# A change to a kernel

A Trainium2 kernel in raw Bass. Each change is traced through the code before it is run; then its result is given, and at the end why.

## The inputs

The reference program's inputs, by name, type and shape:

~~~text
L0_attn_x: float32 [4, 512, 128]
L0_attn_W_state: float32 [128, 128]
L0_attn_b_state: float32 [128]
L0_attn_W_gate: float32 [128, 128]
L0_attn_b_gate: float32 [128]
L0_ffn_ln1_w: float32 [128]
L0_ffn_ln1_b: float32 [128]
L0_ffn_in_proj_w: float32 [384, 128]
L0_ffn_in_proj_b: float32 [384]
L0_ffn_out_proj_w: float32 [128, 128]
L0_ffn_out_proj_b: float32 [128]
L0_ffn_ln2_w: float32 [128]
L0_ffn_ln2_b: float32 [128]
L0_ffn_router_w: float32 [8, 128]
L0_ffn_w1: float32 [8, 128, 256]
L0_ffn_w2: float32 [8, 256, 128]
L1_attn_w_qkv: float32 [128, 3072]
L1_attn_b_qkv: float32 [3072]
L1_attn_w_out: float32 [1024, 128]
L1_attn_b_out: float32 [128]
L1_ffn_Wp1: float32 [128, 128]
L1_ffn_bp1: float32 [128]
L1_ffn_Wp2: float32 [128, 8]
L1_ffn_bp2: float32 [8]
L1_ffn_W1: float32 [8, 128, 256]
L1_ffn_b1: float32 [8, 256]
L1_ffn_W2: float32 [8, 256, 128]
L1_ffn_b2: float32 [8, 128]
L1_ffn_Wo: float32 [128, 128]
L1_ffn_bo: float32 [128]
~~~

## The kernel

This version passes the check below. Parts that the changes do not touch are left out, as marked.

~~~python
from contextlib import ExitStack
import numpy as np
import concourse.bass as bass
from concourse import mybir
ALU = mybir.AluOpType
ACT = mybir.ActivationFunctionType
F32 = mybir.dt.float32
I32 = mybir.dt.int32
X = mybir.AxisListType.X
P = 128
B, T, D = 4, 512, 128
CH = T // P
BD = B * D
H0, HD0 = 16, 8
E = 8
F = 256
FT = F // P
H1, HD1 = 16, 64
PAIRS = H1 // 2
UNIT = 256
UNITS = B * T // UNIT
TB = P // H1
KB = UNIT // TB
MB = KB // 4
OB = MB // 2
# ... lines 26 to 43 stand in the diff
        def sb(name, *shape, dt=F32):
            return ctx.enter_context(nc.sbuf_tensor(name, list(shape), dt))
        def sem(name):
            return ctx.enter_context(nc.semaphore(name))
        bank = [ctx.enter_context(nc.psum_tensor(f"bank{i}", [P, 512], F32)) for i in range(8)]
        ident = sb("ident", P, P)
        w_state = sb("w_state", P, D)
        w_gate = sb("w_gate", P, D)
        w_in = sb("w_in", P, 3 * D)
        w_op = sb("w_op", P, D)
        w_router = sb("w_router", P, E)
        w1 = sb("w1", P, E * F)
        w2 = sb("w2", P, E, FT, D)
        cols0 = sb("cols0", P, 5)
        rows0 = sb("rows0", P, 5 * D)
# ... lines 59 to 72 left out
        exps = sb("exps", P, B)
        def over(tensor, shape, first=0):
            flat = tensor[:]
            while len(flat.shape) > 2:
                flat = flat.rearrange("p a b c -> p a (b c)" if len(flat.shape) == 4 else "p a b -> p (a b)")
            names = "abcd"[:len(shape)]
            flat = flat[:, first:first + int(np.prod(shape))]
            return flat.rearrange(f"p ({' '.join(names)}) -> p {' '.join(names)}", **dict(zip(names, shape)))
        x_tok = sb("x_tok", P, CH, B, D)
        xn_tok = sb("xn_tok", P, CH, B, D)
        xnT = sb("xnT", P, CH, B, P)
# ... lines 84 to 93 stand in the diff
        qkv = heads_words[:, 0:CH * B * 3 * D].rearrange("p (c b n) -> p c b n", c=CH, b=B)
        prod = heads_words[:, CH * B * 3 * D:].rearrange("p (c s n) -> p c s n", c=CH, s=10)
        sc = sb("sc", P, CH, B, B, H0)
        mx0 = sb("mx0", P, CH, B, H0)
        rs0 = sb("rs0", P, CH, B, H0)
        sums_words = sb("sums_words", P, 2 * CH * BD)
        att = sums_words[:, 0:CH * BD].rearrange("p (c b d) -> p c b d", c=CH, b=B)
        attT = over(heads_words, (CH, B, P))
        tz = attT
        tg = over(heads_words, (CH, B, D), CH * BD)
        mix = tg
        hg = over(heads_words, (4, BD), 2 * CH * BD)
        xnb = sums_words[:, CH * BD:].rearrange("p (c b d) -> p c b d", c=CH, b=B)
        x1 = sb("x1", P, CH, B, D)
        h2T = hnT
        lg = sb("lg", P, CH * B, E)
# ... lines 110 to 115 left out
        xn2_tok = over(xnT, (CH, B, D))
        xn2T = sb("xn2T", P, UNITS + 1, UNIT)
# ... lines 118 to 128 left out
        d_early = sem("early_weights_loaded")
# ... lines 130 to 132 left out
        d_out = sem("output_stored")
        ident_zero = sem("ident_zeroed")
        consts = sem("constants_ready")
# ... lines 136 to 142 stand in the diff
        chain_state = sem("chain_state")
        qk_prod = sem("qk_products_ready")
        sc_ready = sem("scores_centred")
        pe_ready = sem("attention_exp_ready")
        prob_ready = sem("attention_probs_ready")
        pv_prod = sem("pv_products_ready")
        att_ready = sem("attention_ready")
        xnb_ready = sem("xn_plus_bias_ready")
        lg_ready = sem("logits_centred")
        ex_ready = sem("router_exp_ready")
        tg_ready = sem("gate_tanh_ready")
        hm_ready = sem("expert_hidden_ready")
        hg_ready = sem("expert_gelu_ready")
        y_ready = sem("expert_out_ready")
        y_free = sem("expert_out_read")
        z_ready = sem("block_sum_ready")
        tz_ready = sem("block_tanh_ready")
        sT_ready = sem("state_turned")
        sT_free = sem("state_turned_read")
        xn2T_ready = sem("xn2_turned")
        xn2T_done = sem("xn2T_written")
# ... lines 164 to 189 left out
        S, TR, O, PR = bank[0:2], bank[2:4], [bank[4], bank[7]], [bank[5], bank[6], bank[4], bank[7]]
# ... lines 191 to 222 left out
        def copy_of(n, half, h):
            src = O[n % 2][half * HD1:(half + 1) * HD1, :].rearrange("p (k t q h) -> p k t q h", k=4, t=TB, h=2)
            dst = onT[h * HD1:(h + 1) * HD1, n * 64:(n + 1) * 64, :].rearrange("p (k j t) q -> p k j (t q)", k=4, j=2)
# ... lines 226 to 232 stand in the diff
            for c in range(CH):
                sp.dma_start(x_tok[:, c], xs[:, c]).then_inc(d_x[c], 16)
                if c == 0:
                    early = [(w_state[:], "w_state"), (cols0[:], "cols0"), (w_in[:], "w_in"),
                             (rows0[:], "rows0"), (w_op[:], "w_op"), (w_router[:], "w_router"),
                             (w_gate[:], "w_gate")]
                    for dst, name in early:
                        sp.dma_start(dst, ins[name]).then_inc(d_early, 16)
# ... lines 241 to 293 left out
        N_EARLY, N_MOE, N_LATE = 7 * 16, 2 * 16, 12 * 16
        @block.gpsimd
        def _(gp):
            nc.gpsimd.memset(ident[:], 0.0).then_inc(ident_zero, 1)
            nc.gpsimd.memset(exps[:], -0.5).then_inc(consts, 1)
            gp.wait_ge(ident_zero, 1)
            nc.gpsimd.affine_select(out=ident[:], in_=ident[:], compare_op=ALU.not_equal, fill=1.0, base=0,
                                    pattern=[[-1, P]], channel_multiplier=1).then_inc(consts, 1)
            nc.gpsimd.memset(zero_state[:], 0.0).then_inc(consts, 1)
            for e in range(E):
# ... lines 304 to 326 stand in the diff
                    q = qkv[:, c, s:s + 1, 0:D].broadcast_to([P, s + 1, D])
# ... lines 328 to 339 stand in the diff
                    for u in range(s + 1):
                        prb = sc[:, c, s, u, :].unsqueeze(2).broadcast_to([P, H0, HD0])
                        dst = att[:, c, 0, :] if s == 0 else prod[:, c, n, :]
                        ins_ = nc.gpsimd.tensor_tensor(
                            dst.rearrange("p (h d) -> p h d", h=H0), prb,
# ... lines 345 to 356 stand in the diff
                    xnb2[:, c], xn2_tok[:, c], rows1[:, D:2 * D].unsqueeze(1).broadcast_to([P, B, D]),
                    ALU.add).then_inc(xnb2_ready, 1)
            def positions_of(chunk):
                nc.gpsimd.tensor_tensor(posb[:], chunk.broadcast_to([P, PAIRS, P]),
                                        bqk[:, 1, :].unsqueeze(2).broadcast_to([P, PAIRS, P]),
                                        ALU.add).then_inc(posb_ready, 1)
# ... lines 363 to 383 left out
        def _(pe):
            def fill(use):
                n = MISC_AT[use]
                if n >= MISC_BANKS:
                    pe.wait_ge(misc_free, n - MISC_BANKS + 1)
                return misc_bank(use)
            def turn(dst, src):
# ... lines 391 to 443 stand in the diff
                              h2T[:, c].rearrange("p b t -> p (b t)"), start=True, stop=True).then_inc(hm_ready, 1)
            def mix_out(i):
                e = i % E
                pe.wait_ge(hg_ready, FT * (i + 1))
# ... lines 448 to 454 left out
                mm.then_inc(y_ready, 1)
            def turn_state(c):
                pe.wait_ge(chain_state, (c + 1) * P)
                if c:
# ... lines 459 to 465 stand in the diff
            hidden(0)
            for i in range(CH * E):
                if i + 1 < CH * E:
                    hidden(i + 1)
# ... lines 470 to 476 stand in the diff
            pe.wait_ge(xn2T_done, CH)
            pe.wait_ge(y_free, CH * E)
            pe.wait_ge(d_late, N_LATE)
            xn2T_cb = xn2T[:, 0:UNITS, :].rearrange("p u t -> p (u t)").rearrange("p (c b t) -> p c b t", c=CH, b=B)
            pe.matmul(bank[2][:, 0:B], w_p1[:], xn2T_cb[:, CH - 1, :, P - 1], start=True, stop=True).then_inc(p1_ready, 1)
# ... lines 482 to 590 left out
                        attention_out(u, 1)
            values(UNITS - 1, last=True)
            for b in range(2):
# ... lines 594 to 627 stand in the diff
            def q_copy(u):
                for quad in range(4):
# ... lines 630 to 677 left out
        def _(dve):
            count = [0]
            def own(ins_):
                count[0] += 1
                ins_.then_inc(vec, 1)
                return count[0]
# ... lines 684 to 688 left out
            def variance(ln, c, done):
                dve.wait_ge(vec, done)
                nc.vector.tensor_scalar(var[:, ln, c, :], mv[:, ln, c, :, 1], EPS, None, ALU.add).then_inc(var_ready, 1)
            def read(use):
                dve.wait_ge(misc_ready, MISC_AT[use] + 1)
                return misc_bank(use)
            def flat(t):
                return t.rearrange("p b t -> p (b t)")
# ... lines 697 to 891 stand in the diff
                for i in range(CH * E):
                    c, e = divmod(i, E)
                    yield from until(MOE_STEP + MOE_PERIOD * i + MOE_LAG)
                    dve.wait_ge(y_ready, i + 1)
                    for b in range(B):
                        if e:
                            dve.wait_ge(vec, last[b])
                        ins_ = nc.vector.scalar_tensor_tensor(
                            out=x1[:, c, b, :], in0=bank[5 + i % 2][:, b * D:(b + 1) * D],
# ... lines 901 to 941 stand in the diff
                    dve.wait_ge(posb_ready, u + 1)
                for h in range(2):
                    rows = slice(h * HD1, (h + 1) * HD1)
# ... lines 945 to 1085 left out
    own = np.zeros((HD1, TB, H1), np.float32)
    own[np.arange(TB), np.arange(TB)] = 1.0
# ... lines 1088 to 1133 left out
~~~

## The check

Each version is built for the chip and then run in the instruction-level simulator with its race detector on. The run must end, and the outputs must be finite and agree with the reference within bounds. A version can fail by a data race, a semaphore race, a deadlock, NaN or inf, wrong values, a read of memory that it has not written, or a refusal by the build. The simulator fills memory that was never written with NaN and refuses most reads of bytes that still belong to an earlier tile. The race detector takes semaphore waits and drains, with what follows from them, as order. Queue order serves between TensorE's matmuls and transposes, except in the row-tile case below; on another engine it does not order a compute instruction's write after an earlier compute instruction's read, whatever the distance. It also counts as data races, when nothing orders them, two engines on one PSUM bank and 32-partition quadrant, reads included; two matmuls from different row tiles of one tiling mode into one bank and quadrant; and two Pool instructions in which different Q7 cores both read or both write the same 16 partitions, the cores being counted from each operand's start partition. A wait on an engine's compute instruction covers its earlier compute instructions. Most reads of SBUF or PSUM bytes last written under another tensor's name are refused, padding included.

## Change 1, to the kernel above

~~~diff
--- before.py
+++ after.py
@@ -26,18 +26,26 @@
 EPS = 1e-5
 NEG = -3.0e38
 MASKED = -1.0e30
-ATT_EXP_STEP = 88
-ROUTER_EXP_STEP = 198
-GATE_TANH_STEP = 160
-MOE_STEP = 200
+XNT_STEP = (0, 13, 19, 26)
+PX_STEP = (0, 19, 25, 32)
+ATT_EXP_STEP = (44, 58, 76, 92)
+ATTT_STEP = (84, 105, 123, 136)
+H2T_STEP = (114, 127, 141, 153)
+ROUTER_EXP_STEP = 160
+MOE_STEP = 166
 MOE_PERIOD = 9
+GATE_TANH_STEP = [MOE_STEP + MOE_PERIOD * c + 1 for c in range(CH)]
 MOE_LAG = 12
+FREE_US = 0.3
+COPY_BANKS = 2
+COPIES = ([(kind, c) for c in range(CH) for kind in ("xnT", "px")]
+          + [("attT", 0), ("attT", 1), ("h2T", 0), ("attT", 2), ("h2T", 1), ("attT", 3), ("h2T", 2), ("h2T", 3)])
+COPY_AT = {use: n for n, use in enumerate(COPIES)}
 MISC_BANKS = 4
-MISC = ([("xnT", 0, 0), ("px", 0, 0)]
-        + [(kind, c, 0) for c in range(1, CH) for kind in ("xnT", "px")]
-        + [("hnT", c, 0) for c in range(CH)]
-        + [("qkv", c, b) for c in range(CH) for b in range(B)]
-        + [(kind, c, 0) for kind in ("attT", "gate", "proj", "h2T", "router") for c in range(CH)])
+MISC = ([("bias", 0, 0)] + [("qkv", 0, b) for b in range(B)] + [("qkv", 1, b) for b in range(B)]
+        + [("qkv", 2, b) for b in range(B)] + [("qkv", 3, b) for b in range(B)]
+        + [("proj", 0, 0), ("proj", 1, 0), ("proj", 2, 0), ("router", 0, 0), ("proj", 3, 0), ("router", 1, 0),
+           ("gate", 0, 0), ("gate", 1, 0), ("router", 2, 0), ("gate", 2, 0), ("gate", 3, 0), ("router", 3, 0)])
 MISC_AT = {use: n for n, use in enumerate(MISC)}
 def build(nc, ins, out):
     with ExitStack() as ctx:
@@ -84,10 +92,12 @@
         px = sb("px", P, CH, B, P)
         state = sb("state", P, CH, B, P)
         zero_state = sb("zero_state", P, B)
-        stats = sb("stats", P, 4, CH, B, 6)
-        mv = sb("mv", P, 4, CH, B, 2)
-        var = sb("var", P, 4, CH, B)
-        rstd = sb("rstd", P, 4, CH, B)
+        stats = sb("stats", P, 3, CH, B, 6)
+        mv = sb("mv", P, 3, CH, B, 2)
+        var = sb("var", P, 3, CH, B)
+        rstd = sb("rstd", P, 3, CH, B)
+        again = sb("again", P, CH, B)
+        ln1_b = sb("ln1_b", P, P)
         z_tok = sb("z_tok", P, CH, B, D)
         hnT = sb("hnT", P, CH, B, P)
         heads_words = sb("heads_words", P, CH * B * 3 * D + CH * 10 * D)
@@ -136,7 +146,13 @@
         vec = sem("vector_step")
         pool = sem("pool_step")
         var_ready = sem("variance_ready")
+        rstd_ready = sem("deviation_ready")
+        again_ready = sem("second_norm_ready")
+        ln1_b_ready = sem("ln1_shift_spread")
+        w_in_ready = sem("w_in_scaled")
         normed = sem("tokens_normed")
+        copy_ready = sem("copy_psum_ready")
+        copied = sem("copy_psum_read")
         misc_ready = sem("misc_psum_ready")
         misc_free = sem("misc_psum_free")
         chain_sum = sem("chain_sum")
@@ -226,7 +242,9 @@
             return dst[:, :, half, :], src[:, :, :, :, h].rearrange("p k t q -> p k (t q)")
         block = ctx.enter_context(nc.Block())
         def misc_bank(use):
-            return bank[1 + MISC_AT[use] % MISC_BANKS]
+            return bank[3 + MISC_AT[use] % MISC_BANKS]
+        def copy_bank(use):
+            return bank[1 + COPY_AT[use] % COPY_BANKS]
         @block.sync
         def _(sp):
             xs = ins["x"].rearrange("b (c p) d -> p c b d", p=P)
@@ -304,23 +322,28 @@
                 nc.gpsimd.memset(falling[:, e:e + 1], float(E - e)).then_inc(consts, 1)
             gp.wait_ge(consts, 3)
             steps = [0]
-            def norm(ln, c, src, dst):
+            def own(ins_):
+                steps[0] += 1
+                ins_.then_inc(pool, 1)
+                gp.wait_ge(pool, steps[0])
+            def deviation(ln, c):
                 gp.wait_ge(var_ready, ln * CH + c + 1)
-                nc.gpsimd.tensor_tensor(rstd[:, ln, c, :], var[:, ln, c, :], exps[:], ALU.pow).then_inc(pool, 1)
-                steps[0] += 1
-                gp.wait_ge(pool, steps[0])
-                for b in range(B):
-                    nc.gpsimd.tensor_scalar(dst[:, c, b, :], src[:, c, b, :], mv[:, ln, c, b, 0:1],
-                                            rstd[:, ln, c, b:b + 1], ALU.subtract, ALU.mult).then_inc(normed, 1)
+                nc.gpsimd.tensor_tensor(rstd[:, ln, c, :], var[:, ln, c, :], exps[:], ALU.pow).then_inc(rstd_ready, 1)
+            def second_norm(c):
+                gp.wait_ge(rstd_ready, c + 1)
+                own(nc.gpsimd.tensor_tensor(again[:, c, :], mv[:, 0, c, :, 1], rstd[:, 0, c, :], ALU.mult))
+                own(nc.gpsimd.tensor_tensor(again[:, c, :], again[:, c, :], rstd[:, 0, c, :], ALU.mult))
+                own(nc.gpsimd.tensor_scalar(again[:, c, :], again[:, c, :], EPS, None, ALU.add))
+                nc.gpsimd.tensor_tensor(again[:, c, :], again[:, c, :], exps[:], ALU.pow).then_inc(again_ready, 1)
             for c in range(CH):
-                norm(0, c, x_tok, xn_tok)
+                deviation(0, c)
                 if c == 0:
+                    gp.wait_ge(d_early, N_EARLY)
+                    nc.gpsimd.tensor_copy(ln1_b[:], cols0[:, 2:3].broadcast_to([P, P])).then_inc(ln1_b_ready, 1)
                     nc.gpsimd.memset(sc[:], MASKED).then_inc(consts, 1)
             for c in range(CH):
-                if c == 0:
-                    gp.wait_ge(normed, B * CH)
-                norm(1, c, xn_tok, z_tok)
-            for c in range(CH):
+                second_norm(c)
+            def qk_products(c):
                 gp.wait_ge(misc_free, MISC_AT[("qkv", c, B - 1)] + 1)
                 n = 0
                 for s in range(B):
@@ -328,12 +351,7 @@
                     ins_ = nc.gpsimd.tensor_tensor(prod[:, c, n:n + s + 1, :], q, qkv[:, c, 0:s + 1, D:2 * D], ALU.mult)
                     n += s + 1
                 ins_.then_inc(qk_prod, 1)
-            for c in range(CH):
-                gp.wait_ge(normed, 2 * B * CH)
-                nc.gpsimd.tensor_tensor(
-                    xnb[:, c], xn_tok[:, c], rows0[:, 3 * D:4 * D].unsqueeze(1).broadcast_to([P, B, D]),
-                    ALU.add).then_inc(xnb_ready, 1)
-            for c in range(CH):
+            def pv_products(c):
                 gp.wait_ge(prob_ready, c + 1)
                 n = 0
                 for s in range(B):
@@ -345,12 +363,31 @@
                             qkv[:, c, u, 2 * D:3 * D].rearrange("p (h d) -> p h d", h=H0), ALU.mult)
                         n += 1
                 ins_.then_inc(pv_prod, 1)
-            for c in range(CH):
-                norm(2, c, x1, z_tok)
+            def plus_bias(c):
+                gp.wait_ge(normed, CH)
+                nc.gpsimd.tensor_tensor(
+                    xnb[:, c], xn_tok[:, c], rows0[:, 3 * D:4 * D].unsqueeze(1).broadcast_to([P, B, D]),
+                    ALU.add).then_inc(xnb_ready, 1)
+            qk_products(0)
+            qk_products(1)
+            pv_products(0)
+            qk_products(2)
+            plus_bias(0)
+            pv_products(1)
+            qk_products(3)
+            plus_bias(1)
+            pv_products(2)
+            deviation(1, 0)
+            plus_bias(2)
+            pv_products(3)
+            deviation(1, 1)
+            plus_bias(3)
+            deviation(1, 2)
+            deviation(1, 3)
             nc.gpsimd.memset(xn2T[:, UNITS, :], 0.0).then_inc(empty_unit, 1)
             for c in range(CH):
-                norm(3, c, x_tok, xn2_tok)
-                gp.wait_ge(normed, (3 * CH + c + 1) * B)
+                deviation(2, c)
+                gp.wait_ge(normed, 2 * CH + c + 1)
                 if c == 0:
                     gp.wait_ge(bc_done, 1)
                 nc.gpsimd.tensor_tensor(
@@ -391,53 +428,84 @@
                 for b in range(B):
                     mm = pe.transpose(dst[:, b * P:(b + 1) * P], src[:, b, :], ident[:])
                 return mm
+            def fill_copy(use):
+                n = COPY_AT[use]
+                if n >= COPY_BANKS:
+                    pe.wait_ge(copied, n - COPY_BANKS + 1)
+                return copy_bank(use)
             def turn_xn(c):
-                pe.wait_ge(normed, B * (c + 1))
-                turn(fill(("xnT", c, 0)), xn_tok[:, c]).then_inc(misc_ready, 1)
+                pe.wait_ge(normed, c + 1)
+                turn(fill_copy(("xnT", c)), xn_tok[:, c]).then_inc(copy_ready, 1)
             def proj_px(c):
-                dst = fill(("px", c, 0))
-                pe.wait_ge(misc_free, MISC_AT[("xnT", c, 0)] + 1)
+                dst = fill_copy(("px", c))
+                pe.wait_ge(copied, COPY_AT[("xnT", c)] + 1)
                 pe.matmul(dst[:], w_state[:], xnT[:, c].rearrange("p b t -> p (b t)"),
-                          start=True, stop=True).then_inc(misc_ready, 1)
-            pe.wait_ge(consts, 11)
-            pe.wait_ge(d_early, N_EARLY)
-            for c in range(CH):
-                turn_xn(c)
-                proj_px(c)
-            for c in range(CH):
-                pe.wait_ge(normed, B * (CH + c + 1))
-                turn(fill(("hnT", c, 0)), z_tok[:, c]).then_inc(misc_ready, 1)
-            for c in range(CH):
-                pe.wait_ge(misc_free, MISC_AT[("hnT", c, 0)] + 1)
-                for b in range(B):
-                    pe.matmul(fill(("qkv", c, b))[:, 0:3 * D], hnT[:, c, b, :], w_in[:],
-                              start=True, stop=True).then_inc(misc_ready, 1)
-            for c in range(CH):
-                pe.wait_ge(att_ready, c + 1)
-                turn(fill(("attT", c, 0)), att[:, c]).then_inc(misc_ready, 1)
+                          start=True, stop=True).then_inc(copy_ready, 1)
             def per_token(use, lhs, rhs, n):
                 dst = fill(use)
                 for b in range(B):
                     mm = pe.matmul(dst[:, b * n:(b + 1) * n], lhs[:, b, :], rhs, start=(b == 0), stop=(b == B - 1),
                                    skip_group_check=True)
                 mm.then_inc(misc_ready, 1)
+            def heads(c):
+                for b in range(B):
+                    pe.matmul(fill(("qkv", c, b))[:, 0:3 * D], xnT[:, c, b, :], w_in[:],
+                              start=True, stop=True).then_inc(misc_ready, 1)
+            def turn_att(c):
+                pe.wait_ge(att_ready, c + 1)
+                turn(fill_copy(("attT", c)), att[:, c]).then_inc(copy_ready, 1)
+            def gate(c):
+                per_token(("gate", c, 0), xnT[:, c], w_gate[:], D)
+            def proj(c):
+                pe.wait_ge(copied, COPY_AT[("attT", c)] + 1)
+                per_token(("proj", c, 0), attT[:, c], w_op[:], D)
+            def turn_h2(c):
+                pe.wait_ge(normed, CH + c + 1)
+                turn(fill_copy(("h2T", c)), z_tok[:, c]).then_inc(copy_ready, 1)
+            def router(c):
+                pe.wait_ge(copied, COPY_AT[("h2T", c)] + 1)
+                per_token(("router", c, 0), h2T[:, c], w_router[:], E)
+            pe.wait_ge(consts, 11)
+            pe.wait_ge(d_early, N_EARLY)
             for c in range(CH):
-                per_token(("gate", c, 0), xnT[:, c], w_gate[:], D)
-            for c in range(CH):
-                pe.wait_ge(misc_free, MISC_AT[("attT", c, 0)] + 1)
-                per_token(("proj", c, 0), attT[:, c], w_op[:], D)
-            for c in range(CH):
-                pe.wait_ge(normed, B * (2 * CH + c + 1))
-                turn(fill(("h2T", c, 0)), z_tok[:, c]).then_inc(misc_ready, 1)
-            for c in range(CH):
-                pe.wait_ge(misc_free, MISC_AT[("h2T", c, 0)] + 1)
-                per_token(("router", c, 0), h2T[:, c], w_router[:], E)
+                turn_xn(c)
+                proj_px(c)
+                if c == 0:
+                    pe.wait_ge(ln1_b_ready, 1)
+                    pe.matmul(fill(("bias", 0, 0))[:, 0:3 * D], ln1_b[:], w_in[:], start=True,
+                              stop=True).then_inc(misc_ready, 1)
+            pe.wait_ge(w_in_ready, 1)
+            heads(0)
+            heads(1)
+            heads(2)
+            heads(3)
+            turn_att(0)
+            proj(0)
+            turn_att(1)
+            proj(1)
+            turn_h2(0)
+            turn_att(2)
+            proj(2)
+            router(0)
+            turn_h2(1)
+            turn_att(3)
+            proj(3)
+            router(1)
+            turn_h2(2)
+            gate(0)
+            gate(1)
+            router(2)
+            turn_h2(3)
+            gate(2)
+            gate(3)
+            router(3)
             def hidden(i):
                 c, e = divmod(i, E)
                 for f in range(FT):
                     n = FT * i + f
                     if n < 4:
                         pe.wait_ge(misc_free, len(MISC))
+                        pe.wait_ge(copied, len(COPIES))
                     else:
                         pe.wait_ge(hg_ready, n - 3)
                     pe.matmul(bank[1 + n % 4][:], w1[:, (e * F + f * P):(e * F + (f + 1) * P)],
@@ -459,7 +527,7 @@
                     pe.wait_ge(xn2T_done, c)
                 turn(bank[7], state[:, c]).then_inc(sT_ready, 1)
             def turn_xn2(c):
-                pe.wait_ge(normed, B * (3 * CH + c + 1))
+                pe.wait_ge(normed, 2 * CH + c + 1)
                 pe.wait_ge(sT_free, c + 1)
                 turn(bank[7], xn2_tok[:, c]).then_inc(xn2T_ready, 1)
             pe.wait_ge(d_moe, N_MOE)
@@ -470,7 +538,7 @@
                 mix_out(i)
                 if i >= E and i % E == 1:
                     turn_state(i // E - 1)
-                if i >= E and i % E == 5:
+                if i >= E and i % E == 7:
                     turn_xn2(i // E - 1)
             turn_state(CH - 1)
             turn_xn2(CH - 1)
@@ -594,34 +662,70 @@
                 attention_out(UNITS - 1, b, last=True)
         @block.scalar
         def _(act):
+            def halves(t):
+                return t.rearrange("p b t -> p (b t)")
+            def copy_half(use, h, dst, bias=None, scale=1.0):
+                c = use[1]
+                if h == 0:
+                    act.wait_ge(copy_ready, COPY_AT[use] + 1)
+                cols = slice(h * 256, (h + 1) * 256)
+                o, i = halves(dst[:, c])[:, cols], copy_bank(use)[:, cols]
+                ins_ = (nc.scalar.copy(o, i) if bias is None else
+                        nc.scalar.activation(o, i, ACT.Identity, bias=bias, scale=scale))
+                if h:
+                    ins_.then_inc(copied, 1)
             def side(t):
                 for c in range(CH):
-                    if t == ATT_EXP_STEP + 6 * c:
+                    for h in range(2):
+                        if c and t == XNT_STEP[c] + h:
+                            copy_half(("xnT", c), h, xnT)
+                        if c and t == PX_STEP[c] + h:
+                            copy_half(("px", c), h, px, cols0[:, 0:1])
+                        if t == ATTT_STEP[c] + h:
+                            copy_half(("attT", c), h, attT)
+                        if t == H2T_STEP[c] + h:
+                            copy_half(("h2T", c), h, h2T, cols0[:, 4:5], cols0[:, 3:4])
+                        if t == GATE_TANH_STEP[c] + 2 * h:
+                            act.wait_ge(misc_free, MISC_AT[("gate", c, 0)] + 1)
+                            cols = slice(2 * h, 2 * h + 2)
+                            o = nc.scalar.activation(tg[:, c, cols], tg[:, c, cols], ACT.Tanh, scale=0.5)
+                            if h:
+                                o.then_inc(tg_ready, 1)
+                        if t == MOE_STEP + MOE_PERIOD * E * (c + 1) + MOE_LAG + 2 * h:
+                            act.wait_ge(z_ready, c + 1)
+                            cols = slice(2 * h, 2 * h + 2)
+                            o = nc.scalar.activation(tz[:, c, cols], x1[:, c, cols], ACT.Tanh, scale=0.5)
+                            if h:
+                                o.then_inc(tz_ready, 1)
+                    if t == ATT_EXP_STEP[c]:
                         act.wait_ge(sc_ready, c + 1)
                         nc.scalar.activation(sc[:, c].rearrange("p a b h -> p (a b h)"),
                                              sc[:, c].rearrange("p a b h -> p (a b h)"), ACT.Exp,
                                              scale=float(HD0) ** -0.5).then_inc(pe_ready, 1)
-                    if t == GATE_TANH_STEP + c:
-                        act.wait_ge(misc_free, MISC_AT[("gate", c, 0)] + 1)
-                        nc.scalar.activation(tg[:, c], tg[:, c], ACT.Tanh, scale=0.5).then_inc(tg_ready, 1)
-                    if t == MOE_STEP + MOE_PERIOD * E * (c + 1) + MOE_LAG:
-                        act.wait_ge(z_ready, c + 1)
-                        nc.scalar.activation(tz[:, c], x1[:, c], ACT.Tanh, scale=0.5).then_inc(tz_ready, 1)
                 if t == ROUTER_EXP_STEP:
                     act.wait_ge(lg_ready, 1)
                     nc.scalar.activation(ex[:], ex[:], ACT.Exp).then_inc(ex_ready, 1)
                 i, r = divmod(t - MOE_STEP, MOE_PERIOD)
-                if 0 <= i < CH * E and r in (0, 4):
-                    n = FT * i + r // 4
-                    act.wait_ge(hm_ready, n + 1)
-                    if n >= 4:
-                        act.wait_ge(y_ready, n // 2 - 1)
-                    nc.scalar.activation(hg[:, n % 4, :], bank[1 + n % 4][:], ACT.Gelu).then_inc(hg_ready, 1)
+                if 0 <= i < CH * E and r in (0, 2, 4, 6):
+                    n, h = FT * i + r // 4, r // 2 % 2
+                    if h == 0:
+                        act.wait_ge(hm_ready, n + 1)
+                        if n >= 4:
+                            act.wait_ge(y_ready, n // 2 - 1)
+                    cols = slice(h * 256, (h + 1) * 256)
+                    o = nc.scalar.activation(hg[:, n % 4, cols], bank[1 + n % 4][:, cols], ACT.Gelu)
+                    if h:
+                        o.then_inc(hg_ready, 1)
+            act.wait_ge(d_early, N_EARLY)
+            for h in range(2):
+                copy_half(("xnT", 0), h, xnT)
+            for h in range(2):
+                copy_half(("px", 0), h, px, cols0[:, 0:1])
             for t in range(T):
                 act.wait_ge(chain_sum, t + 1)
                 nc.scalar.activation(state[:, t // P, :, t % P], bank[0][:, 0:B], ACT.Tanh).then_inc(chain_state, 1)
                 side(t)
-            for t in range(T, MOE_STEP + MOE_PERIOD * E * CH + MOE_LAG + 1):
+            for t in range(T, MOE_STEP + MOE_PERIOD * E * CH + MOE_LAG + 3):
                 side(t)
             act.wait_ge(p1_ready, 1)
             nc.scalar.activation(a1[:], bank[2][:, 0:B], ACT.Gelu, bias=b_p1[:]).then_inc(a1_ready, 1)
@@ -697,195 +801,240 @@
             def ln_stats(ln, c, src):
                 for b in range(B):
                     stats_of(ln, c, src, b)
-                    yield
+                    yield 0.2
                 base = count[0] - B
                 for b in range(B):
                     last = aggr_of(ln, c, b, base + b + 1)
                     if b % 2:
-                        yield
+                        yield 0.15
                 variance(ln, c, last)
-                yield
-            def evac_xnT(c):
-                nc.vector.tensor_copy(flat(xnT[:, c]), read(("xnT", c, 0))[:]).then_inc(misc_free, 1)
-            def evac_px(c):
-                nc.vector.tensor_scalar(flat(px[:, c]), read(("px", c, 0))[:], cols0[:, 0:1], None,
-                                        ALU.add).then_inc(misc_free, 1)
+                yield 0.07
+            def norm(ln, c, src, dst):
+                dve.wait_ge(rstd_ready, ln * CH + c + 1)
+                for b in range(B):
+                    ins_ = nc.vector.tensor_scalar(dst[:, c, b, :], src[:, c, b, :], mv[:, ln, c, b, 0:1],
+                                                   rstd[:, ln, c, b:b + 1], ALU.subtract, ALU.mult)
+                    if b == B - 1:
+                        ins_.then_inc(normed, 1)
+                    yield 0.2
             dve.wait_ge(d_x[0], 16)
             for _ in ln_stats(0, 0, x_tok):
                 pass
+            for _ in norm(0, 0, x_tok, xn_tok):
+                pass
             dve.wait_ge(d_early, N_EARLY)
-            evac_xnT(0)
-            evac_px(0)
             slot = [0]
             def until(t):
                 while slot[0] < t:
-                    yield
+                    yield None
             def prep(c):
                 dve.wait_ge(tz_ready, c + 1)
                 dve.wait_ge(tg_ready, c + 1)
-                m = own(nc.vector.scalar_tensor_tensor(out=flat(x1[:, c]), in0=flat(tz[:, c]), scalar=1.0, in1=flat(x1[:, c]),
-                                                       op0=ALU.add, op1=ALU.mult))
-                yield
-                dve.wait_ge(vec, m)
-                m = own(nc.vector.scalar_tensor_tensor(out=flat(mix[:, c]), in0=flat(tg[:, c]), scalar=1.0, in1=flat(x1[:, c]),
-                                                       op0=ALU.add, op1=ALU.mult))
-                yield
-                dve.wait_ge(vec, m)
+                parts = [slice(0, 2), slice(2, 4)]
+                for i in parts:
+                    m = own(nc.vector.scalar_tensor_tensor(out=flat(x1[:, c, i]), in0=flat(tz[:, c, i]), scalar=1.0,
+                                                           in1=flat(x1[:, c, i]), op0=ALU.add, op1=ALU.mult))
+                    yield 0.34
+                for h, i in enumerate(parts):
+                    dve.wait_ge(vec, m - 1 + h)
+                    own(nc.vector.scalar_tensor_tensor(out=flat(mix[:, c, i]), in0=flat(tg[:, c, i]), scalar=1.0,
+                                                       in1=flat(x1[:, c, i]), op0=ALU.add, op1=ALU.mult))
+                    yield 0.34
                 dve.wait_ge(sT_ready, c + 1)
-                m = nc.vector.scalar_tensor_tensor(out=flat(mix[:, c]), in0=bank[7][:], scalar=0.25, in1=flat(mix[:, c]),
-                                                   op0=ALU.mult, op1=ALU.mult)
-                m.then_inc(sT_free, 1)
-                yield
-                dve.wait_ge(sT_free, c + 1)
-                own(nc.vector.tensor_tensor(flat(x_tok[:, c]), flat(x_tok[:, c]), flat(mix[:, c]), ALU.add))
-                yield
-                dve.wait_ge(vec, count[0])
-                yield from ln_stats(3, c, x_tok)
+                for h, i in enumerate(parts):
+                    dve.wait_ge(vec, m + 1 + h)
+                    own(nc.vector.scalar_tensor_tensor(out=flat(mix[:, c, i]), in0=bank[7][:, h * 256:(h + 1) * 256],
+                                                       scalar=0.25, in1=flat(mix[:, c, i]), op0=ALU.mult, op1=ALU.mult))
+                    yield 0.34
+                dve.wait_ge(vec, m + 4)
+                dve.sem_inc(sT_free, 1)
+                for i in parts:
+                    own(nc.vector.tensor_tensor(flat(x_tok[:, c, i]), flat(x_tok[:, c, i]), flat(mix[:, c, i]), ALU.add))
+                    yield 0.34
+                dve.wait_ge(vec, m + 6)
+                yield from ln_stats(2, c, x_tok)
+                yield from norm(2, c, x_tok, xn2_tok)
             def evac_xn2T(c):
                 dve.wait_ge(xn2T_ready, c + 1)
-                nc.vector.tensor_copy(xn2T[:, 2 * c:2 * c + 2, :].rearrange("p u t -> p (u t)"), bank[7][:]
-                                      ).then_inc(xn2T_done, 1)
+                for h in range(2):
+                    ins_ = nc.vector.tensor_copy(xn2T[:, 2 * c + h, :], bank[7][:, h * UNIT:(h + 1) * UNIT])
+                    if h:
+                        ins_.then_inc(xn2T_done, 1)
+                    yield 0.34
+            def heads(c):
+                dve.wait_ge(again_ready, c + 1)
+                for b in range(B):
+                    nc.vector.scalar_tensor_tensor(out=qkv[:, c, b, :], in0=read(("qkv", c, b))[:, 0:3 * D],
+                                                   scalar=again[:, c, b:b + 1], in1=rows0[:, 0:3 * D],
+                                                   op0=ALU.mult, op1=ALU.add).then_inc(misc_free, 1)
+                    yield 0.47
+            def att_scores(c):
+                dve.wait_ge(qk_prod, c + 1)
+                n = 0
+                for s in range(B):
+                    last = own(nc.vector.tensor_reduce(
+                        sc[:, c, s, 0:s + 1, :].rearrange("p u h -> p (u h)"),
+                        prod[:, c, n:n + s + 1, :].rearrange("p u (h d) -> p (u h) d", h=H0), X, ALU.add))
+                    n += s + 1
+                    yield 0.13 * s + 0.2
+                dve.wait_ge(vec, last)
+                last = own(nc.vector.tensor_reduce(mx0[:, c], sc[:, c].rearrange("p s u h -> p s h u"), X, ALU.max))
+                yield 0.34
+                dve.wait_ge(vec, last)
+                nc.vector.tensor_tensor(sc[:, c], sc[:, c], mx0[:, c].unsqueeze(2).broadcast_to([P, B, B, H0]),
+                                        ALU.subtract).then_inc(sc_ready, 1)
+                assert slot[0] <= ATT_EXP_STEP[c], (c, slot)
+                yield 0.34
+            def att_probs(c):
+                yield from until(ATT_EXP_STEP[c] + 1)
+                dve.wait_ge(pe_ready, c + 1)
+                last = own(nc.vector.tensor_reduce(rs0[:, c], sc[:, c].rearrange("p s u h -> p s h u"), X, ALU.add))
+                yield 0.34
+                dve.wait_ge(vec, last)
+                last = own(nc.vector.reciprocal(rs0[:, c], rs0[:, c]))
+                yield 0.47
+                dve.wait_ge(vec, last)
+                nc.vector.tensor_tensor(sc[:, c], sc[:, c], rs0[:, c].unsqueeze(2).broadcast_to([P, B, B, H0]),
+                                        ALU.mult).then_inc(prob_ready, 1)
+                yield 0.34
+            def att_values(c):
+                dve.wait_ge(pv_prod, c + 1)
+                n = 1
+                for s in range(1, B):
+                    ins_ = nc.vector.tensor_reduce(att[:, c, s, :], prod[:, c, n:n + s + 1, :].rearrange("p u e -> p e u"),
+                                                   X, ALU.add)
+                    n += s + 1
+                    if s < B - 1:
+                        yield 0.2 + 0.13 * s
+                ins_.then_inc(att_ready, 1)
+                assert slot[0] < ATTT_STEP[c], (c, slot)
+                yield 0.6
+            def gate_sum(c):
+                for h in range(2):
+                    i = slice(2 * h, 2 * h + 2)
+                    ins_ = nc.vector.tensor_tensor(
+                        tg[:, c, i], read(("gate", c, 0))[:, h * 256:(h + 1) * 256].rearrange("p (b d) -> p b d", b=2),
+                        rows0[:, 4 * D:5 * D].unsqueeze(1).broadcast_to([P, 2, D]), ALU.add)
+                    if h:
+                        ins_.then_inc(misc_free, 1)
+                        assert slot[0] < GATE_TANH_STEP[c], (c, slot)
+                    yield 0.34
+            def attention_sum(c):
+                dve.wait_ge(xnb_ready, c + 1)
+                for h in range(2):
+                    i = slice(2 * h, 2 * h + 2)
+                    ins_ = nc.vector.tensor_tensor(flat(x1[:, c, i]), read(("proj", c, 0))[:, h * 256:(h + 1) * 256],
+                                                   flat(xnb[:, c, i]), ALU.add)
+                    if h:
+                        ins_.then_inc(misc_free, 1)
+                    yield 0.34
+                dve.wait_ge(misc_free, MISC_AT[("proj", c, 0)] + 1)
+                yield from ln_stats(1, c, x1)
+            def second(c):
+                yield from norm(1, c, x1, z_tok)
+                assert slot[0] < H2T_STEP[c], (c, slot)
+            def logits(c):
+                ins_ = nc.vector.tensor_copy(lg[:, c * B:(c + 1) * B, :],
+                                             read(("router", c, 0))[:, 0:B * E].rearrange("p (b e) -> p b e", b=B))
+                ins_.then_inc(misc_free, 1)
+                yield 0.1
             def side():
+                dve.wait_ge(misc_ready, 1)
+                nc.vector.tensor_scalar(w_in[:], w_in[:], cols0[:, 1:2], None, ALU.mult).then_inc(w_in_ready, 1)
+                yield 0.4
+                own(nc.vector.tensor_tensor(rows0[:, 0:3 * D], misc_bank(("bias", 0, 0))[:, 0:3 * D], rows0[:, 0:3 * D],
+                                            ALU.add))
+                yield 0.47
+                dve.wait_ge(vec, count[0])
+                dve.sem_inc(misc_free, 1)
                 for c in range(1, CH):
                     dve.wait_ge(d_x[c], 16)
                     yield from ln_stats(0, c, x_tok)
-                for c in range(1, CH):
-                    evac_xnT(c)
-                    yield
-                    yield
-                    yield
-                    evac_px(c)
-                    yield
-                for c in range(CH):
-                    if c == 0:
-                        dve.wait_ge(normed, B * CH)
-                    yield from ln_stats(1, c, xn_tok)
-                for c in range(CH):
-                    nc.vector.tensor_scalar(flat(hnT[:, c]), read(("hnT", c, 0))[:], cols0[:, 1:2], cols0[:, 2:3],
-                                            ALU.mult, ALU.add).then_inc(misc_free, 1)
-                    yield
-                for c in range(CH):
-                    for b in range(B):
-                        nc.vector.tensor_tensor(qkv[:, c, b, :], read(("qkv", c, b))[:, 0:3 * D], rows0[:, 0:3 * D],
-                                                ALU.add).then_inc(misc_free, 1)
-                        yield
-                dve.wait_ge(consts, 12)
-                for c in range(CH):
-                    dve.wait_ge(qk_prod, c + 1)
-                    n = 0
-                    for s in range(B):
-                        last = own(nc.vector.tensor_reduce(
-                            sc[:, c, s, 0:s + 1, :].rearrange("p u h -> p (u h)"),
-                            prod[:, c, n:n + s + 1, :].rearrange("p u (h d) -> p (u h) d", h=H0), X, ALU.add))
-                        n += s + 1
-                        yield
-                    dve.wait_ge(vec, last)
-                    last = own(nc.vector.tensor_reduce(mx0[:, c], sc[:, c].rearrange("p s u h -> p s h u"), X, ALU.max))
-                    yield
-                    dve.wait_ge(vec, last)
-                    nc.vector.tensor_tensor(sc[:, c], sc[:, c], mx0[:, c].unsqueeze(2).broadcast_to([P, B, B, H0]),
-                                            ALU.subtract).then_inc(sc_ready, 1)
-                    assert slot[0] <= ATT_EXP_STEP + 6 * c, slot
-                    yield
-                for c in range(CH):
-                    yield from until(ATT_EXP_STEP + 6 * c + 1)
-                    dve.wait_ge(pe_ready, c + 1)
-                    last = own(nc.vector.tensor_reduce(rs0[:, c], sc[:, c].rearrange("p s u h -> p s h u"), X, ALU.add))
-                    yield
-                for c in range(CH):
-                    dve.wait_ge(vec, last - CH + 1 + c)
-                    own(nc.vector.reciprocal(rs0[:, c], rs0[:, c]))
-                    yield
-                last += CH
-                for c in range(CH):
-                    dve.wait_ge(vec, last - CH + 1 + c)
-                    nc.vector.tensor_tensor(sc[:, c], sc[:, c], rs0[:, c].unsqueeze(2).broadcast_to([P, B, B, H0]),
-                                            ALU.mult).then_inc(prob_ready, 1)
-                    yield
-                for _ in range(6):
-                    yield
-                for c in range(CH):
-                    dve.wait_ge(pv_prod, c + 1)
-                    n = 1
-                    for s in range(1, B):
-                        ins_ = nc.vector.tensor_reduce(att[:, c, s, :], prod[:, c, n:n + s + 1, :].rearrange("p u e -> p e u"),
-                                                       X, ALU.add)
-                        n += s + 1
-                        if s < B - 1:
-                            yield
-                    ins_.then_inc(att_ready, 1)
-                    yield
-                for c in range(CH):
-                    nc.vector.tensor_copy(flat(attT[:, c]), read(("attT", c, 0))[:]).then_inc(misc_free, 1)
-                    yield
-                for c in range(CH):
-                    nc.vector.tensor_tensor(tg[:, c], read(("gate", c, 0))[:].rearrange("p (b d) -> p b d", b=B),
-                                            rows0[:, 4 * D:5 * D].unsqueeze(1).broadcast_to([P, B, D]), ALU.add).then_inc(misc_free, 1)
-                    yield
-                for c in range(CH):
-                    dve.wait_ge(xnb_ready, c + 1)
-                    nc.vector.tensor_tensor(flat(x1[:, c]), read(("proj", c, 0))[:], flat(xnb[:, c]), ALU.add).then_inc(misc_free, 1)
-                    yield
-                for c in range(CH):
-                    dve.wait_ge(misc_free, MISC_AT[("proj", c, 0)] + 1)
-                    yield from ln_stats(2, c, x1)
-                for c in range(CH):
-                    nc.vector.tensor_scalar(flat(h2T[:, c]), read(("h2T", c, 0))[:], cols0[:, 3:4], cols0[:, 4:5],
-                                            ALU.mult, ALU.add).then_inc(misc_free, 1)
-                    yield
-                for c in range(CH):
-                    ins_ = nc.vector.tensor_copy(lg[:, c * B:(c + 1) * B, :],
-                                                 read(("router", c, 0))[:, 0:B * E].rearrange("p (b e) -> p b e", b=B))
-                    ins_.then_inc(misc_free, 1)
-                    yield
+                    if c >= 2:
+                        yield from norm(0, c - 1, x_tok, xn_tok)
+                for _ in range(2):
+                    yield None
+                yield from norm(0, CH - 1, x_tok, xn_tok)
+                yield from heads(0)
+                yield from heads(1)
+                yield from att_scores(0)
+                yield from heads(2)
+                yield from att_scores(1)
+                yield from att_probs(0)
+                yield from heads(3)
+                yield from att_scores(2)
+                yield from att_probs(1)
+                yield from att_values(0)
+                yield from att_scores(3)
+                yield from att_probs(2)
+                yield from attention_sum(0)
+                yield from att_values(1)
+                yield from att_probs(3)
+                yield from second(0)
+                yield from attention_sum(1)
+                yield from att_values(2)
+                yield from second(1)
+                yield from attention_sum(2)
+                yield from logits(0)
+                yield from att_values(3)
+                yield from second(2)
+                yield from attention_sum(3)
+                yield from logits(1)
+                yield from gate_sum(0)
+                yield from second(3)
+                yield from gate_sum(1)
+                yield from logits(2)
+                yield from gate_sum(2)
+                yield from gate_sum(3)
+                yield from logits(3)
                 dve.wait_ge(misc_free, MISC_AT[("router", CH - 1, 0)] + 1)
                 def wide(v):
                     return v.unsqueeze(2).broadcast_to([P, CH * B, E])
                 fall = falling[:].unsqueeze(1).broadcast_to([P, CH * B, E])
                 m = own(nc.vector.tensor_reduce(r16[:, 0], lg[:], X, ALU.max))
-                yield
+                yield 0.2
                 dve.wait_ge(vec, m)
                 nc.vector.tensor_tensor(ex[:], lg[:], wide(r16[:, 0]), ALU.subtract).then_inc(lg_ready, 1)
                 assert slot[0] <= ROUTER_EXP_STEP, slot
-                yield
+                yield 0.2
                 def first_max(src, top, n, hot):
                     m = own(nc.vector.tensor_tensor(hot[:], src[:], wide(top), ALU.is_equal))
                     dve.wait_ge(vec, m)
                     m = own(nc.vector.tensor_tensor(hot[:], hot[:], fall, ALU.mult))
-                    yield
+                    yield 0.2
                     dve.wait_ge(vec, m)
                     m = own(nc.vector.tensor_reduce(r16[:, n], hot[:], X, ALU.max))
                     dve.wait_ge(vec, m)
                     own(nc.vector.tensor_tensor(hot[:], hot[:], wide(r16[:, n]), ALU.is_equal))
-                    yield
+                    yield 0.2
                 yield from first_max(lg, r16[:, 0], 1, oh1)
                 dve.wait_ge(vec, count[0])
                 m = own(nc.vector.scalar_tensor_tensor(out=lg2[:], in0=oh1[:], scalar=NEG, in1=lg[:], op0=ALU.mult, op1=ALU.add))
-                yield
+                yield 0.2
                 dve.wait_ge(vec, m)
                 m = own(nc.vector.tensor_reduce(r16[:, 2], lg2[:], X, ALU.max))
                 dve.wait_ge(vec, m)
                 yield from first_max(lg2, r16[:, 2], 3, oh2)
                 dve.wait_ge(vec, count[0])
                 own(nc.vector.tensor_tensor(oh1[:], oh1[:], oh2[:], ALU.add))
-                yield
+                yield 0.2
                 yield from until(ROUTER_EXP_STEP + 1)
                 dve.wait_ge(ex_ready, 1)
                 m = own(nc.vector.tensor_reduce(r16[:, 4], ex[:], X, ALU.add))
-                yield
+                yield 0.2
                 dve.wait_ge(vec, m)
                 m = own(nc.vector.reciprocal(r16[:, 5], r16[:, 4]))
                 own(nc.vector.tensor_tensor(ex[:], ex[:], oh1[:], ALU.mult))
-                yield
+                yield 0.2
                 dve.wait_ge(vec, m + 1)
                 own(nc.vector.tensor_tensor(gates[:], ex[:], wide(r16[:, 5]), ALU.mult))
-                yield
+                yield 0.2
                 def constants():
                     dve.wait_ge(d_late, N_LATE)
                     nc.vector.tensor_scalar(rows1[:, D:2 * D], rows1[:, D:2 * D], 0.3, None, ALU.mult).then_inc(bc_done, 1)
-                    yield
+                    yield 0.2
                     nc.vector.tensor_scalar(bq8[:], bqk[:, 0, :], float(HD1) ** -0.5, None, ALU.mult).then_inc(bc_done, 1)
-                    yield
+                    yield 0.2
                 spare = constants()
                 dve.wait_ge(vec, count[0])
                 last = [None] * B
@@ -901,41 +1050,46 @@
                             scalar=gates[:, c * B + b, e:e + 1], in1=x1[:, c, b, :], op0=ALU.mult, op1=ALU.add)
                         last[b] = own(ins_)
                         if b < B - 1:
-                            yield
+                            yield 0.2
                     dve.wait_ge(vec, last[B - 1])
                     dve.sem_inc(y_free, 1)
                     if e == E - 1:
                         dve.sem_inc(z_ready, 1)
-                    yield
+                    yield 0.2
                     if c and e == 1:
                         spare = prep(c - 1)
                     for _ in range(4):
-                        next(spare, None)
-                        yield
-                    if c and e == 6:
-                        for _ in spare:
-                            yield
-                        evac_xn2T(c - 1)
+                        yield next(spare, 0.0) or 0.1
+                    if c and e == 7:
+                        yield from spare
+                        yield from evac_xn2T(c - 1)
             work = side()
+            budget = 0.0
             for t in range(T):
                 if t == 0:
                     dve.wait_ge(consts, 3)
                     prev = zero_state[:]
-                    dve.wait_ge(misc_free, 2)
+                    dve.wait_ge(copied, 2)
                 else:
                     dve.wait_ge(chain_state, t)
                     prev = state[:, (t - 1) // P, :, (t - 1) % P]
                 if t and t % P == 0:
-                    dve.wait_ge(misc_free, MISC_AT[("px", t // P, 0)] + 1)
+                    dve.wait_ge(copied, COPY_AT[("px", t // P)] + 1)
                 nc.vector.tensor_tensor(bank[0][:, 0:B], px[:, t // P, :, t % P], prev, ALU.add).then_inc(chain_sum, 1)
                 slot[0] = t
-                next(work, None)
+                budget = min(budget + FREE_US, FREE_US)
+                while budget > 0:
+                    spent = next(work, None)
+                    if spent is None:
+                        break
+                    budget -= spent
             slot[0] = 10 ** 6
             for _ in work:
                 pass
             for _ in prep(CH - 1):
                 pass
-            evac_xn2T(CH - 1)
+            for _ in evac_xn2T(CH - 1):
+                pass
             def k_copy(u, quad):
                 dve.wait_ge(k_ready, 4 * u + quad + 1)
                 if quad == 0:
~~~

### Trace

1. Hunks in order.
 - Constants: per-chunk step tuples, `FREE_US = 0.3`, `COPIES` on two banks, `MISC` reordered on four banks.
 - Buffers: `stats`, `mv`, `var`, `rstd` go from 4 to 3 norms; `again` and `ln1_b` are new.
 - Semaphores: `rstd_ready`, `again_ready`, `ln1_b_ready`, `w_in_ready`, `copy_ready`, `copied`.
 - Banks: `misc_bank` is bank 3 to 6, `copy_bank` is bank 1 or 2.
 - Pool: the norm is split into `deviation` and `second_norm`; products are interleaved.
 - PE: `fill_copy`, a bias matmul, `heads` reading `xnT`, interleaved order; `hidden` also waits `copied`; `turn_xn2` moves to i % E == 7.
 - ScalarE: PSUM copies in halves at fixed steps, with halved tanh and gelu.
 - VectorE: `norm` moves here, generators yield costs, and the loop spends a budget per step.

2. Is the new algebra right? `xn_tok` has mean near 0 and variance var*rstd², so `again` = (var*rstd² + EPS)^-0.5 is the second deviation. `w_in` is scaled by `cols0[:, 1:2]` per input row, and the matmul of `ln1_b` with unscaled `w_in` puts the shift's product on all 128 rows. VectorE scales `w_in` only after `dve.wait_ge(misc_ready, 1)`, so that matmul has read it. PE reads the scaled form after `w_in_ready`. No value fault appears.

3. Does dropping `dve.wait_ge(consts, 12)` leave the memset of `sc` unordered? VectorE's first write to `sc` follows `dve.wait_ge(qk_prod, c + 1)`, and Pool issues that product after the memset. The check says a wait on an engine's compute instruction covers its earlier compute instructions, so this closes.

4. Does `attT` overwrite live `qkv` now that the chunks are interleaved? `attT` takes words 0 to 2047: chunks 0 to 2 lie in qkv chunk 0 (0 to 1535), and chunk 3 lies in qkv chunk 1. The ScalarE copy for chunk 0 waits `copy_ready`, from PE after `att_ready` 1, from VectorE after `pv_prod` 1, which is Pool's last read of qkv chunk 0. Chunk 3 follows `pv_prod` 4. `tg` is written after `att_values(3)`, so `pv_prod` 4 covers it as well. Ordered.

5. Are the copy counts in order? `COPIES` starts xnT0, px0, xnT1, px1, xnT2, px2, xnT3, px3. ScalarE makes the first two before the loop (`copied` 2). At t = 13, 14 comes xnT1 (3). At t = 19, 20 come px1 then xnT2, since `for c` visits c = 1 first (4, 5). px2 at t = 25, 26 gives 6, xnT3 at 26, 27 gives 7, and px3 at 32, 33 gives 8. The increments match the numbering.

6. How far can VectorE and ScalarE run apart? VectorE at slot t waits `chain_state` t, issues the add with `chain_sum` to t + 1, then runs `next(work, None)`. ScalarE at t waits `chain_sum` t + 1, does the tanh, then `side(t)`. So while VectorE is blocked inside its work at slot t, ScalarE can finish `side(t)` but not start step t + 1. Any VectorE wait at slot t may rely only on ScalarE sides up to t.

7. When do the first norms fall? Costs so far: 0.4 + 0.47 = 0.87. Each `ln_stats` costs 4*0.2 + 2*0.15 + 0.07 = 1.17. After chunks 1 and 2 that is 3.21, and the last part of `norm(0, 1)` starts at 3.81. Total budget after slot t is 0.3(t + 1), since negative remainders carry over, so it runs at slot 12. ScalarE's `side(13)` waits for its transpose, which slot 12 feeds. `norm(0, 2)` starts at 5.18 and its last part at 5.78, in slot 19. `side(19)` can wait on that. Both pass.

8. When does `heads(0)` start on VectorE? The sum after `norm(0, 2)` is 5.98, below the 6.0 available at slot 19, so the first `yield None` falls there and breaks. The second falls at slot 20. Slot 21 has budget 0.3 and issues two parts of `norm(0, CH - 1)`, ending at -0.1. Slot 22 has 0.2 and issues the third. Slot 23 has 0.3, issues the fourth (`normed` 4), and 0.1 remains, so the generator enters `heads(0)` within slot 23. A rounding remainder could only move this by a slot.

9. What does `heads(0)` wait for? `read(("qkv", 0, 0))` waits `misc_ready` >= `MISC_AT` 1 + 1 = 2. The bias matmul gives 1. The second increment is PE's first `heads(0)` matmul, which stands after the whole loop `turn_xn(c)`, `proj_px(c)` for c = 0..3.

10. Can PE get there? `turn_xn(3)` is copy use 6 and waits `copied` 5, reached at ScalarE's t = 20, plus `normed` 4, issued by slot 23. `proj_px(3)` is use 7: `fill_copy` waits `copied` 6, then `pe.wait_ge(copied, COPY_AT[("xnT", c)] + 1)` waits 7. The sixth comes in `side(26)` and the seventh in `side(27)`. VectorE stopped at slot 23 has brought `chain_sum` only to 24, so ScalarE ends `side(23)` and waits for `chain_sum` 25.

11. The cycle is therefore: VectorE waits `misc_ready` 2 from PE; PE waits `copied` 6 from ScalarE; ScalarE waits `chain_sum` 25 from VectorE. Could another path supply one of these? `copied` has no other incrementer among the printed lines, and PE executes its waits in program order. Slot 23 is at least three short of 26 and four short of 27, so small cost errors do not rescue it.

12. Would a Python assert refuse the build first? From slot 23 on, available cost is 0.1 + 0.3(t - 23).
 - `sc_ready` of chunk 0 is at 5.68, slot 42, against 44. Chunk 1 is at 9.82, slot 56, against 58. Chunk 2 is at 15.11, slot 74, against 76. Chunk 3 is at 19.91, slot 90, against 92.
 - `att_ready` comes at slots 81, 103, 121, 134, against 84, 105, 123, 136.
 - `second` ends at about 112, 125, 139, 151, against 114, 127, 141, 153.
 - The first gate sum is near 147, far below 167. `lg_ready` falls near 159, against 160.
 All asserts hold, so the program is built and its wait cycle remains.

13. Remaining places, briefly. `dve.sem_inc(misc_free, 1)` for the bias follows `dve.wait_ge(vec, count[0])`, so bank 3 is released after the read. `sT_free` follows `vec` m + 4, covering both reads of bank 7. `turn_xn2` at i % E == 7 precedes VectorE's evacuation at e == 7. `hidden` waits all 29 of `MISC` and all 16 of `COPIES` before reusing banks 1 to 4. None of these is met before slot 23.

14. Weighing: the wait cycle depends on no timing and arises on every schedule, early in the recurrence. No race or value fault was found ahead of it. The forecast is a deadlock, with VectorE, PE and ScalarE waiting on one another around step 23.

Verdict before the run: it deadlocks (chance of passing: 6 in 100).

### Result

The version deadlocked.

~~~text
DeadlockException: Deadlock detected!
simulate(): machine quiescent with 39 timeline(s) still parked — deadlock:
  core 0 I-1701: parked on SemWait { wait: SyncWait { sync_type: semaphore, id: 123, ant_name: Some("chain_sum"), wait_mode: sem_ge_imm, wait_value: Some(25), wait_reg: None }, receive_overhead_ns: 8 }
  core 0 I-268: parked on SemWait { wait: SyncWait { sync_type: semaphore, id: 122, ant_name: Some("misc_psum_free"), wait_mode: sem_ge_imm, wait_value: Some(5), wait_reg: None }, receive_overhead_ns: 35 }
[cut]
~~~

## Trying a fix

Steps 8 to 11 found it: the wait for `chain_sum` 25 is ScalarE's, and `misc_psum_free` 5 is likely Pool's in `qk_products(0)`; the message is cut. PE must issue `heads(0)` before `proj_px(3)`. Separately, `prep`'s `m + 4` and `m + 6` ignore interleaved `vec` increments.

~~~diff
--- before.py
+++ after.py
@@ -475,6 +475,7 @@
                     pe.matmul(fill(("bias", 0, 0))[:, 0:3 * D], ln1_b[:], w_in[:], start=True,
                               stop=True).then_inc(misc_ready, 1)
-            pe.wait_ge(w_in_ready, 1)
-            heads(0)
+                if c == CH - 2:
+                    pe.wait_ge(w_in_ready, 1)
+                    heads(0)
             heads(1)
             heads(2)
@@ -847,10 +848,10 @@
                                                        scalar=0.25, in1=flat(mix[:, c, i]), op0=ALU.mult, op1=ALU.mult))
                     yield 0.34
-                dve.wait_ge(vec, m + 4)
+                dve.wait_ge(vec, count[0])
                 dve.sem_inc(sT_free, 1)
                 for i in parts:
                     own(nc.vector.tensor_tensor(flat(x_tok[:, c, i]), flat(x_tok[:, c, i]), flat(mix[:, c, i]), ALU.add))
                     yield 0.34
-                dve.wait_ge(vec, m + 6)
+                dve.wait_ge(vec, count[0])
                 yield from ln_stats(2, c, x_tok)
                 yield from norm(2, c, x_tok, xn2_tok)
~~~

After `proj_px(2)`, `heads(0)` needs only `w_in_ready` and `misc_free` 1, both early. VectorE reaches `heads(1)` near slot 29, after `side(27)` supplies `copied` 7. VectorE's slots and asserts stay unchanged. Four expert sums stand between `prep`'s groups of four parts, so `count[0]` now covers the reads of bank 7 and the `x_tok` sums. Later fixed-step waits have margins of only one or two slots, and left-out lines could hide another fault. Chance of passing: 82 in 100.

The patched version passed the check.

The run confirms that the wait cycle is gone and that the asserts and later waits hold in the simulator; the patched version was not run on a chip. Moving `heads(0)` cures it. Both `count[0]` edits correct miscounts for chunks 0 to 2, but no run tested them alone. Without the first the `x_tok` sums wait for m + 4 and read `mix`, which the instructions at m + 7 and m + 8 write; the waits for `chain_state` between them already order these. The second miscount was harmless too. The sums at m + 9 and m + 10 are already covered by `dve.wait_ge(vec, last[B - 1])` at e == 3, which waits for m + 14. The try's margins of only one or two slots do not hold throughout: `att_ready` of chunk 0 comes at slot 81 against 84, and the first gate sum near 147 against 167. "PE must issue" is too strong: VectorE could instead enter `heads(0)` from slot 27, with the later step constants moved.

## Why change 1 failed

The deciding rule comes from the code: each engine executes its waits in program order. Before the change VectorE made the PSUM copies itself, in the order in which TensorE filled the banks, so no copy waited for a later ScalarE step. A chip would hang too, since these are unsatisfiable semaphore waits, which the Trainium skill's page on debugging hangs lists as a cause. Not run on a chip.

The trace in hindsight. The forecast was right, and steps 8 to 11 decided it. Two side remarks in step 13 are false. It says that none of its places is met before slot 23, but the bias release, `dve.sem_inc(misc_free, 1)`, comes at cost 0.87, in slot 2. It also says that `sT_free` follows `vec` m + 4, covering both reads of bank 7. For chunks 0 to 2 `prep` is interleaved with the expert sums, whose four `own` calls at e == 2 take counts m + 3 to m + 6. The bank 7 reads are then m + 7 and m + 8, and that wait does not cover them; for chunk 3, where `prep` runs on its own, it does. What orders TensorE's next write there is the `normed` wait in `turn_xn2`. The same wait does not cover the writes of `mix` at m + 7 and m + 8, which the `x_tok` sums of those chunks read; the waits for `chain_state` between them do. Neither remark has a part in the deadlock, which comes first, and the patched version waits for `count[0]` instead. The recount agrees with step 7 and with the slots of step 12, for example 42, 56, 74 and 90, and `lg_ready` at 159. Step 11's claim of no other `copied` incrementer covers printed lines only; the deadlock bears it out. The result also settles that no build assert fired first.

To carry over. When work that a third engine waits for, such as PSUM evacuations, moves to an engine that is paced step by step by another engine's loop, check each wait of that loop's side work: the producer's in-order queue must reach the awaited increment using only steps already issued.
